# A change to a kernel

A Trainium2 kernel in raw Bass. Each change is traced through the code before it is run; then its result is given, and at the end why.

## The inputs

The reference program's inputs, by name, type and shape:

~~~text
x: float32 [3125, 256]
src: int32 [50000]
dst: int32 [50000]
edge_type_8: int32 [50000]
edge_weight: float32 [50000]
L0_gnn_weight: float32 [256, 256]
L0_gnn_bias: float32 [256]
L1_gnn_weight: float32 [8, 256, 256]
L1_gnn_bias: float32 [256]
~~~

## The kernel

This version passes the check below. Parts that the changes do not touch are left out, as marked.

~~~python
import concourse.bass as bass
from concourse import mybir
from contextlib import ExitStack
def gnn_kernel(nc, x, src, dst, etype, ew, w0, b0, w1, b1, out):
    f32, i32 = mybir.dt.float32, mybir.dt.int32
    bf16, f16, f32r = mybir.dt.bfloat16, mybir.dt.float16, mybir.dt.float32r
    ALU = mybir.AluOpType
    ACT = mybir.ActivationFunctionType
    ds = bass.ds
    P = 128
    N, D = x.shape
    E = src.shape[0]
    R = w1.shape[0]
    KC = D // P
    NB = -(-N // P)
    NFULL = N // P
    NREST = N - NFULL * P
    NP = NB * P
    EP = 125
    EC = E // EP
    CH = 2
    CCS = (200, 200, 110, 135, 155)
    NS = len(CCS)
    CC = max(CCS)
    G = 5
    OFF = [sum(CCS[0 if s < CH else CH:s]) for s in range(NS)]
    TGS = [-(-EP * c // P) for c in CCS]
    TS = [tg + NB - 1 for tg in TGS]
    T, TG = max(TS), max(TGS)
    MS = [sum(TS[:s]) for s in range(NS + 1)]
    GS = [sum(TGS[:s]) for s in range(NS + 1)]
    FR = 4
    SR = FR * G
    LAG = 4
    AH = 5
    OR = 10
    RF = 4
    RING = 4
    RR = 32
    ENDING = 20
    assert EP * EC == E and sum(CCS[:CH]) == EC == sum(CCS[CH:])
    assert all(c % G == 0 and EP * c % P and tg % RF == 0 and t % LAG == 0 and P < t <= 2 * P and RR < tg < 256
               for c, tg, t in zip(CCS, TGS, TS))
    BEHIND = (0, 8, 3, 3, 3)
    def at_step(m, c):
        return c * (TS[m] - ENDING) // CCS[m + 1]
    def columns_at(m, t):
        return [c for c in range(CCS[m + 1]) if at_step(m, c) == t]
    def every(m):
        return 4 if TS[m] > 190 else 2
    def chain(m):
        return every(m) * NB
    def place_step(m, j):
        first, last = chain(m) + 24, TS[m] - ENDING + 2
        return first + j * (last - first) // (PAIRS - 1)
    TU = 5
    SG = 8
    HR = 2
    TAIL = 28
    G1 = R // 2
    CP = 130
    CQ = CCS[0] - CP
    FIRST = [b * 9 // 2 for b in range(NB)]
    MORE = 45
    assert CP % G == 0 and MORE % G == 0 and FIRST[-1] < CP and NB == TU * TU
    def last_apart(s):
        return s == NS - 1
    def begins(s, k):
        return EP * CCS[s] * k // (NB - 1 if last_apart(s) else NB)
    def ends(s, k):
        return TS[s] if k == NB - 1 else begins(s, k + 1) // P + k + 1
    ENDED = [ends(NS - 1, k) for k in range(NB)]
    READY = [ends(CH - 1, k) for k in range(NB)]
    NEED = [[t - min(k for k in range(NB) if t < ends(s, k)) for t in range(TS[s])] for s in range(NS)]
    assert all(0 <= b - a <= 1 for n in NEED for a, b in zip(n, n[1:])) and all(n[-1] == tg - 1 for n, tg in zip(NEED, TGS))
    RANK_UNIT = 32768
    Q = 32
    PARTS = ((0, RANK_UNIT), (Q, P), (2 * Q, 1))
    KP = 3 * Q
    OTHER = 2.0 ** 20
    PAIRS = (NB + 1) // 2
    XP = ((0, 6), (6, 12), (12, 18), (18, NFULL))
    HELD = 20
    NSF = (5, 5, 2, 2, 2)
    EPS = 1e-5
    KEY_LOW = 16
    table0 = nc.dram_tensor("table0", [NP, D], f32, kind="Internal").ap()
    table1 = nc.dram_tensor("table1", [R * NP, D], f32, kind="Internal").ap()
    tables = (table0, table1)
    scattered = nc.dram_tensor("scattered", [P * T, 2], f32, kind="Internal").ap()
    back_rows = scattered.rearrange("(p t) k -> p (t k)", p=P)
    def col0(s):
        return CP + sum(CCS[1:s]) if s else 0
    ctx = ExitStack()
    with ctx:
        def sb(name, shape, dt=f32):
            return ctx.enter_context(nc.sbuf_tensor(name, shape, dt))
        at = {}
        def sb_under(name, shape, dt=f32):
            at[name] = -(-nc.sbuf_base // 32) * 32
            return sb(name, shape, dt)
        def sb_over(under, name, shape, dt, off=0):
            return nc.alloc_sbuf_tensor_at(name, shape, dt, offset=at[under] + off)
        def sem(name):
            return ctx.enter_context(nc.semaphore(name))
# ... lines 106 to 114 left out
        part = sb("part", [P, 1])
        ident = sb("ident", [P, P])
        ones = sb("ones", [P, P])
        zeros16 = sb("zeros16", [P, 2 * T], bf16)
# ... lines 119 to 135 left out
        ew_part = [sb_under(f"ew_part{k}", [EP, EC]) for k in range(3)]
# ... lines 137 to 177 left out
        at_tile = [sb(f"at_tile{k}", [P, 2, TG]) for k in range(2)]
        idx_T = sb("idx_T", [P, 2, P])
# ... lines 180 to 182 left out
        idx = [sb(f"idx{k}", [P, T], i32) for k in range(2)]
# ... lines 184 to 186 left out
        before = sb_over("rows", "before", [P, P], f32, off=HELD * D * 4)
# ... lines 188 to 215 left out
        bank = [ctx.enter_context(nc.psum_tensor(f"bank{i}", [P, 512], f32)) for i in range(8)]
        SB = (0, 1, 6)
        RANK = bank[7]
        def bank_h0(k):
            return bank[(5, 3)[k % 2]][:, 0:D].rearrange("p (k n) -> p k n", k=KC)
        def bank_t0(k):
            return bank[(4, 2)[k % 2]][:, 0:D]
        def ring_of(s):
            return (oh_p0, oh_f0) if s < CH else (oh_p, oh_f)
        def sorted_field(s, k):
            return bank[SB[k // 2]][:, k % 2 * TS[s]:(k % 2 + 1) * TS[s]]
        transposed = bank[1][:, 0:D].rearrange("p (k n) -> p k n", k=KC)
        def steps_of(s, h):
            return min(P, TS[s] - h * P)
        def index_steps(s, h):
            return bank[SB[0]][0:steps_of(s, h), h * P:(h + 1) * P]
        def index_tiles(s):
            return bank[SB[0]][:, 2 * P:2 * P + TGS[s]]
        def ring_rows(s):
            return rows1 if s >= CH else rows0
        def table_bank(q):
            return bank[5 + q % 2]
        def totals(s):
            return RANK[0:KP, 0:CCS[s]]
        def place_bank(s, j):
            return (bank[2] if s == 0 and j % 2 else RANK)[0:EP, :]
        def column(k):
            return RANK[0:KP, 320 + k:321 + k]
        def message_bank(m, t):
            pair = t // 2 + (MS[m] - MS[CH] if m >= CH else 0) // 2
            return bank[2 + pair % (3 if m == 1 else 4)][:, t % 2 * D:(t % 2 + 1) * D]
        def message_ring(m, t):
            if m in (1, CH) and t < RING:
                return RING
            return 6 if m == 1 else 2 * RING
# ... lines 251 to 287 left out
        s_sorted = sem("s_sorted")
        s_index = sem("s_index")
        s_decoded = sem("s_decoded")
        s_stats = [sem(f"s_stats{i}") for i in range(2)]
# ... lines 292 to 298 left out
        s_wlo = sem("s_wlo")
        s_mm = [sem(f"s_mm{i}") for i in range(2)]
        s_staged = sem("s_staged")
        s_stored0 = [sem(f"s_stored0_{k}") for k in range(2)]
        s_stored1 = [sem(f"s_stored1_{u}") for u in range(SG)]
        s_bankfree = sem("s_bankfree")
        s_agg = sem("s_agg")
        s_recip = sem("s_recip")
        s_idxstep = sem("s_idxstep")
        s_idxturned = sem("s_idxturned")
        s_idxT = sem("s_idxT")
        s_idxtile = sem("s_idxtile")
        s_rows = [sem(f"s_rows{u}") for u in range(RR)]
        s_ohm = sem("s_ohm")
        s_msg = sem("s_msg")
        s_acc = sem("s_acc")
        s_final = sem("s_final")
        s_out = sem("s_out")
        block = ctx.enter_context(nc.Block())
        @block.sync
        def _(sp):
            def edges(a):
                return a.rearrange("(p c) -> p c", p=EP)
            sp.dma_start(dst_i[:, :], edges(dst)).then_inc(s_dst, 16)
            sp.dma_start(src_i[:, :], edges(src)).then_inc(s_edges, 16)
# ... lines 324 to 327 left out
            x_blocks = x[0:NFULL * P, :].rearrange("(b p) d -> p b d", p=P)
            for k, (lo, hi) in enumerate(XP):
                sp.dma_start(x_sb[:, lo:hi, :], x_blocks[:, lo:hi, :]).then_inc(s_xpart[k], 16)
            sp.dma_start(w0_sb[:, :, :], w0.rearrange("(k p) d -> p k d", p=P)).then_inc(s_w, 16)
            sp.dma_start(bias1[:, :], b1.partition_broadcast(P)).then_inc(s_bias, 16)
# ... lines 333 to 369 left out
        def _(pool):
            allow = dict(allow_small_or_imprecise_dtypes=True)
            nc.gpsimd.iota(iota_p[:, :], pattern=[[1, P]], base=0, channel_multiplier=0, **allow)
            nc.gpsimd.iota(part[:, :], pattern=[[0, 1]], base=0, channel_multiplier=1, **allow)
# ... lines 374 to 379 left out
            nc.gpsimd.iota(iota_g16[:, :, :], pattern=[[1, P], [0, G]], base=0, channel_multiplier=0,
                           **allow).then_inc(s_const, 1)
            pool.wait_ge(s_zeroed, 32)
            pool.wait_ge(s_pay, 1)
            pool.nop(nofuse=True)
            for c in range(CQ):
                pool.indirect_dma_start(
                    out=scattered[:, :], out_offset=bass.IndirectOffsetOnAxis(ap=place[:, c:c + 1], axis=0),
                    in_=pay[:, c, :], in_offset=None).then_inc(s_scat, 16)
            pool.wait_ge(s_scat, 16 * CQ)
            pool.wait_ge(s_h[0], 2)
            pool.dma_start(back[:, :, :].rearrange("p t k -> p (t k)"), back_rows).then_inc(s_back, 16)
            for k in range(2):
                pool.wait_ge(s_stored0[k], (NB + 1 - k) // 2 * 16)
            def gathers(s, table):
                pool.wait_ge(s_index, s + 1)
                for t in range(TGS[s]):
                    g = GS[s] + t
                    if t % RF == 0:
                        before_t, m = t + RF - 1 - RR, s
                        if before_t < 0 and s not in (0, CH):
                            before_t, m = before_t + TGS[s - 1], s - 1
                        if before_t >= 0:
                            pool.wait_ge(s_msg, MS[m] + min(TS[m] - 1, before_t + NB - 1) + 1)
                        pool.nop(nofuse=True)
                    pool.indirect_dma_start(
                        out=ring_rows(s)[:, g % RR, :], out_offset=None, in_=table[:, :],
                        in_offset=bass.IndirectOffsetOnAxis(ap=idx[s % 2][:, t:t + 1], axis=0),
                    ).then_inc(s_rows[g % RR], 16)
            for s in range(CH):
                gathers(s, table0)
            for q in range(NB * G1 - SG, NB * G1):
                pool.wait_ge(s_stored1[q % SG], 16 * (q // SG + 1))
            for s in range(CH, NS):
                gathers(s, table1)
        @block.scalar
        def _(act):
# ... lines 417 to 420 left out
            def mean(b):
                nc.scalar.activation(x1_sb[:, b, :], x_sb[:, b, :], ACT.Identity, scale=-1.0 / D,
                                     accum_out=st_mean[:, b:b + 1]).then_inc(s_stats[0], 1)
            def deviation(b):
                nc.scalar.activation(x1_sb[:, b, :], x_sb[:, b, :], ACT.Square, bias=st_mean[:, b:b + 1],
                                     accum_out=st_sq[:, b:b + 1]).then_inc(s_stats[0], 1)
# ... lines 427 to 429 left out
            deviation(NFULL)
            for k, (lo, hi) in enumerate(XP):
                act.wait_ge(s_xpart[k], 16)
                for b in range(lo, hi):
                    mean(b)
                act.wait_ge(s_stats[0], 2 + lo + hi)
                for b in range(lo, hi):
                    deviation(b)
            act.wait_ge(s_stats[0], 2 * NB)
            nc.scalar.activation(st_std[:, :], st_sq[:, :], ACT.Sqrt, bias=eps_t[:, 0:1],
                                 scale=1.0 / D).then_inc(s_std[0], 1)
            def scaled_fields(s, group, r, cols):
                act.wait_ge(s_ohp, group + (col0(s) // G + 1))
                if s == 0:
                    fields = ((4, ew_part[2]),) if cols >= MORE else ((3, ew_part[1]), (4, ew_part[2]))
                elif s < CH:
                    fields = ((2, ew_part[0]), (3, ew_part[1]), (4, ew_part[2]))
                else:
                    fields = ((0, hi32[s % 2]), (1, lo32[s % 2]))
                places, into = ring_of(s)
                for v in range(G):
                    for k, f in fields:
                        last = nc.scalar.activation(into[k][:, r, :, v], places[:, r, :, v], ACT.Copy,
                                                    scale=f[:, cols + v:cols + v + 1])
                    last.then_inc(s_fieldready, 1)
            act.wait_ge(s_norm[0], 1)
            act.wait_ge(s_ewpart, 1)
            def table0_part(c):
                for b in range(NB):
                    k = b % TU
                    if c == FIRST[b]:
                        if b >= TU:
                            act.wait_ge(s_tp[0], b - TU + 1)
                        nc.scalar.activation(h0[:, k, :], x_sb[:, b, :], ACT.Relu, bias=shift[:, b:b + 1],
                                             scale=rstd[:, b:b + 1]).then_inc(s_h[0], 1)
                    if c == FIRST[b] + 11:
                        act.wait_ge(s_tp[0], b + 1)
                        if b >= TU:
                            act.wait_ge(s_mm[0], b - TU + 1)
                        nc.scalar.activation(hT0[:, k, :, :], bank_h0(b), ACT.Copy).then_inc(s_hT[0], 1)
                    if c == FIRST[b] + 24:
                        act.wait_ge(s_mm[0], b + 1)
                        if b > 1:
                            act.wait_ge(s_stored0[b % 2], b // 2 * 16)
                        nc.scalar.activation(stage0[:, b % 2, :], bank_t0(b), ACT.Copy).then_inc(s_staged, 1)
            for c in range(FIRST[-1] + 25):
                if c < CP and c % G == 0:
                    scaled_fields(0, c // G, c // G % FR, c)
                table0_part(c)
            def sort_group(s, c):
                scaled_fields(s, c // G, c // G % FR, c + (OFF[s] if s < CH else 0))
            def phase(m):
                for c in range(0, CCS[m + 1], G):
                    sort_group(m + 1, c)
            phase(0)
            act.wait_ge(s_w, 16 * (1 + KC))
            for k in range(KC):
                nc.scalar.activation(w1_hi[:, k, :, :], w1_sb[:, k, :, :], ACT.Copy).then_inc(s_whi, 1)
            x1_flat = x1_sb[:, :, :].rearrange("p b d -> p (b d)")
            def table_part(t):
                for k in range(NB):
                    if t == READY[k] + 6:
                        act.wait_ge(s_stats[1], k + 1)
                        nc.scalar.activation(st_std[:, k:k + 1], mv[:, k, 1:2], ACT.Sqrt,
                                             bias=eps_t[:, 0:1]).then_inc(s_std[1], 1)
                    if t == READY[k] + 10:
                        _, (off,) = nc.values_load_multi_w_load_instructions(
                            ready_off[0:1, k:k + 1], engines=[mybir.EngineType.Activation], min_val=0,
                            max_val=(NB - 1) * D,
                            skip_runtime_bounds_check_because="ready_off holds block numbers times D")
                        act.wait_ge(s_norm[1], k + 1)
                        if k >= HR:
                            act.wait_ge(s_tp[1], k + 1 - HR)
                        nc.scalar.activation(h_ring[:, k % HR, :], x1_flat[:, ds(off, D)], ACT.Relu,
                                             bias=shift[:, k:k + 1], scale=rstd[:, k:k + 1]).then_inc(s_h[1], 1)
                    if t == READY[k] + 15:
                        act.wait_ge(s_tp[1], k + 1)
                        if k >= HR:
                            act.wait_ge(s_mm[1], (k + 1 - HR) * G1)
                        nc.scalar.activation(hT_hi[:, k % HR, :, :], transposed, ACT.Copy).then_inc(s_hT[1], 1)
                    for g in range(G1):
                        if t == READY[k] + 21 + 2 * g:
                            q = k * G1 + g
                            act.wait_ge(s_mm[1], q + 1)
                            if q >= SG:
                                act.wait_ge(s_stored1[q % SG], 16 * (q // SG))
                            nc.scalar.activation(stage1[:, q % SG, :], table_bank(q)[:, :],
                                                 ACT.Copy).then_inc(s_bankfree, 1)
# ... lines 518 to 530 left out
        def _(dve):
            steps = [0]
            def step(ins):
                steps[0] += 1
                ins.then_inc(s_dve, 1)
                dve.wait_ge(s_dve, steps[0])
            V = nc.vector
            dve.sem_inc(s_acc, 1)
# ... lines 539 to 552 left out
            def chunk(a, s):
                return a[:, OFF[s]:OFF[s] + CCS[s]]
            def own(a, s):
                return a[:, 0:CCS[s]]
            def buckets(s):
                node = dst_i if s < CH else src_i
                step(V.tensor_scalar(own(tmp_i, s), chunk(node, s), 7, None, ALU.logical_shift_right))
                step(V.tensor_copy(own(bucket, s), own(tmp_i, s)))
            def keys(s):
                node, other = (dst_i, src_i) if s < CH else (src_i, dst_i)
                hi, lo = (hi16, lo16) if s < CH else (hi32, lo32)
                as_i = own(tmp_i, s)
                as_f, key_lo, key_hi, row_f = (own(a, s) for a in scratch)
                step(V.tensor_scalar(as_i, chunk(node, s), P - 1, None, ALU.bitwise_and))
                step(V.tensor_copy(key_lo, as_i))
                step(V.tensor_copy(row_f, chunk(other, s)))
                if s >= CH:
                    step(V.tensor_copy(as_f, chunk(type_i, s)))
                    step(V.scalar_tensor_tensor(row_f, as_f, float(NP), row_f, ALU.mult, ALU.add))
                step(V.tensor_copy(as_i, row_f))
                step(V.tensor_scalar(as_i, as_i, 4, None, ALU.logical_shift_right))
                step(V.tensor_copy(key_hi, as_i))
                step(V.scalar_tensor_tensor(as_f, key_hi, -float(KEY_LOW), row_f, ALU.mult, ALU.add))
                step(V.tensor_scalar(own(hi[s % 2], s), key_hi, 1.0, None, ALU.add))
                step(V.scalar_tensor_tensor(own(lo[s % 2], s), as_f, float(P), key_lo, ALU.mult, ALU.add))
            def first_half(s):
                return pos_acc[:, 0:CCS[s]]
            def both_halves(s):
                return pos_acc[:, 0:2 * CCS[s]]
            def masks(s, b):
                V.tensor_scalar(mask[:, b * CCS[s]:(b + 1) * CCS[s]], own(bucket, s), iota_p[0:EP, b:b + 1], None,
                                ALU.is_equal).then_inc(s_mask, 1)
            def count_ahead(s, piece=None):
                if piece in (None, 0):
                    dve.wait_ge(s_total, s + 1)
                    step(V.tensor_copy(own(in_column, s), totals(s)))
                if piece in (None, 1):
                    step(V.tensor_tensor_scan(own(ahead, s), own(in_column, s), own(in_column, s), 0.0, ALU.add, ALU.max))
            def counts(s):
                return ahead[0:NB, CCS[s] - 1:CCS[s]]
# ... lines 593 to 606 left out
            def take_places(s, j):
                dve.wait_ge(s_places, j + (s * PAIRS + 1))
                dve.wait_ge(s_min, j + s * PAIRS)
                acc = first_half(s) if j == PAIRS - 1 else both_halves(s)
                V.tensor_tensor(acc, acc, place_bank(s, j)[:, 0:CCS[s] if j == PAIRS - 1 else 2 * CCS[s]],
                                ALU.min).then_inc(s_min, 1)
            def block_edges(s, piece=None):
                count_ahead(s, piece)
                if piece in (None, 2):
                    V.tensor_scalar(diag[:, :], ident_q[:, :], counts(s), None, ALU.mult).then_inc(s_diag, 1)
            def rank_chain(s, u):
                if 1 <= u <= 3:
                    block_edges(s, u - 1)
                if u == 5:
                    order_keys(s, 0)
                if u == 8:
                    order_keys(s, 1)
                if 12 <= u <= 17:
                    begin_blocks(s, u - 12)
                if u in (21, 22):
                    step_tiles(s, u - 21)
# ... lines 628 to 663 left out
            def step_tiles(s, piece=None):
                k, n_steps = s % 3, TS[s]
                if piece in (None, 0):
                    dve.wait_ge(s_tilerow, s + 1)
                    V.tensor_scalar(tile_off[k][:, 0:n_steps], RANK[0:1, 0:n_steps], -float(D), float((NB - 1) * D), ALU.mult, ALU.min)
                    V.tensor_tensor(step_tile[:, 0:n_steps], iota_t16[0:1, 0:n_steps], RANK[0:1, T:T + n_steps], ALU.add)
                    for h in range(2):
                        n = steps_of(s, h)
                        last = V.tensor_scalar(tile_col[0:n, h:h + 1], RANK[0:n, 2 * T + h:2 * T + h + 1], part[0:n, 0:1],
                                               float(h * P), ALU.add, ALU.add)
                    if s in (CH - 1, NS - 1):
                        row, off = (done_row, done_off) if s == NS - 1 else (ready_row, ready_off)
                        V.tensor_scalar(row[:, :], RANK[0:1, 448:448 + NB], float(P), None, ALU.mult)
                        V.tensor_scalar(off[:, :], RANK[0:1, 448:448 + NB], float(D), None, ALU.mult)
                    step(last)
                if piece in (None, 1):
                    step(V.tensor_scalar(slot_off[k][:, 0:n_steps], step_tile[:, 0:n_steps], float(GS[s]), None, ALU.add))
                    for h in range(2):
                        n = steps_of(s, h)
                        V.tensor_scalar(at_tile[s % 2][0:n, h, 0:TGS[s]], iota_t16[0:n, 0:TGS[s]], tile_col[0:n, h:h + 1], None,
                                        ALU.is_equal)
                    step(V.tensor_scalar(slot_off[k][:, 0:n_steps], slot_off[k][:, 0:n_steps], RR - 1, D.bit_length() - 1,
                                         ALU.bitwise_and, ALU.logical_shift_left))
                    V.sem_inc(s_tileoff, 1)
# ... lines 688 to 704 left out
            def over_places(a, c):
                return a[:, c:c + G].rearrange("p (m g) -> p m g", m=1).broadcast_to(group_of)
            def sort_fields(s, c, group, r):
                places, into = ring_of(s)
                dve.wait_ge(s_sortfree, c + (G + col0(s)))
                V.tensor_tensor(places[:, r, :, :], iota_g16[0:EP, :, :], over_places(pos_p[s % 2], c),
                                ALU.is_equal).then_inc(s_ohp, 1)
                if s < CH:
                    dve.wait_ge(s_ohp, group + col0(s) // G + 1)
                    V.tensor_tensor(into[0][:, r, :, :], places[:, r, :, :], over_places(hi16[s % 2], c), ALU.mult)
                    V.tensor_tensor(into[1][:, r, :, :], places[:, r, :, :], over_places(lo16[s % 2], c), ALU.mult)
                if s == 0:
                    V.tensor_tensor(into[2][:, r, :, :], places[:, r, :, :], over_places(ew16[0], c), ALU.mult)
                    if c >= MORE:
                        V.tensor_tensor(into[3][:, r, :, :], places[:, r, :, :], over_places(ew16[1], c), ALU.mult)
            def sort_tile(s, c):
                V.tensor_scalar(oh_t[:, c % SR, 0:TS[s]], iota_t16[0:EP, 0:TS[s]], pos_t[s % 2][:, c:c + 1], None,
                                ALU.is_equal).then_inc(s_sortready, 1)
            def steps_wide(a, s):
                return a[:, 0:TS[s]]
            def decode_index(s):
                q = s % 2
                dec_i, dec_j = (steps_wide(dec[k], s).bitcast(i32) for k in (0, 1))
                dec_f, dec_g = steps_wide(dec[2], s), steps_wide(dec[3], s)
                dve.wait_ge(s_sorted, s + 1)
                step(V.tensor_copy(dec_g, sorted_field(s, 0)))
                step(V.scalar_tensor_tensor(dec_f, dec_g, float(KEY_LOW * P), sorted_field(s, 1), ALU.mult, ALU.add))
                if s == 0:
                    dve.wait_ge(s_back, 16)
                    step(V.tensor_tensor(dec_f, dec_f, back[:, :, 0], ALU.add))
                step(V.tensor_copy(dec_i, dec_f))
                step(V.tensor_scalar(dec_j, dec_i, 7, None, ALU.logical_shift_right))
                V.tensor_scalar(steps_wide(idx[q], s).bitcast(f32), dec_j, -float(KEY_LOW), 0.0, ALU.add,
                                ALU.max).then_inc(s_idxstep, 1)
            def turn_index(s):
                dve.wait_ge(s_idxturned, s + 1)
                for h in range(2):
                    last = V.tensor_copy(idx_T[0:steps_of(s, h), h, :], index_steps(s, h))
                last.then_inc(s_idxT, 1)
            def tile_index(s):
                dve.wait_ge(s_idxtile, s + 1)
                V.tensor_copy(idx[s % 2][:, 0:TGS[s]], index_tiles(s)).then_inc(s_index, 1)
            def decode_local(s):
                q = s % 2
                dec_i, dec_k = (steps_wide(dec[k], s).bitcast(i32) for k in (0, 3))
                dec_f, dec_g = steps_wide(dec[2], s), steps_wide(dec[3], s)
                at, weight = steps_wide(local[q], s), steps_wide(ew_s[q], s)
                step(V.tensor_scalar(dec_k, dec_i, P - 1, None, ALU.bitwise_and))
                step(V.tensor_copy(at, dec_k))
                step(V.tensor_scalar(dec_g, dec_f, 0.0, -2.0 * P, ALU.is_equal, ALU.mult))
                step(V.tensor_tensor(at, at, dec_g, ALU.add))
                if s < CH:
                    step(V.tensor_copy(dec_g, sorted_field(s, 2)))
                    step(V.tensor_tensor(dec_g, dec_g, sorted_field(s, 3), ALU.add))
                    step(V.tensor_tensor(weight, dec_g, sorted_field(s, 4), ALU.add))
                if s == 0:
                    step(V.tensor_tensor(weight, weight, back[:, :, 1], ALU.add))
                V.sem_inc(s_decoded, 1)
            def one_hot(s, t):
                slot = (MS[s] + t) % OR
                if s < CH:
                    V.tensor_scalar(oh_m[:, slot, :], iota_p[:, :], local[s % 2][:, t:t + 1],
                                    ew_s[s % 2][:, t:t + 1], ALU.is_equal, ALU.mult).then_inc(s_ohm, 1)
                else:
                    V.tensor_scalar(oh_m[:, slot, :], iota_p[:, :], local[s % 2][:, t:t + 1], None,
                                    ALU.is_equal).then_inc(s_ohm, 1)
            def offsets(s, t):
                _, got = nc.values_load_multi_w_load_instructions(
                    tile_off[s % 3][0:1, t:t + LAG], engines=[mybir.EngineType.DVE], min_val=0,
                    max_val=(NB - 1) * D, skip_runtime_bounds_check_because="step_tiles() clamps them")
                return got
            def accumulate(s, off, t):
                acc = (x1_sb if s < CH else agg1)[:, :, :].rearrange("p b d -> p (b d)")
                dve.wait_ge(s_acc, MS[s] + t + 1)
                V.tensor_tensor(acc[:, ds(off, D)], acc[:, ds(off, D)], message_bank(s, t), ALU.add).then_inc(s_acc, 1)
            def steps_of_phase(m, side=None, summed=None, after=None):
                for t in range(TS[m]):
                    back = (m, t - LAG) if t >= LAG else (m - 1, TS[m - 1] - LAG + t) if m not in (0, CH) else None
                    if back and t % LAG == 0:
                        got = offsets(*back)
                    if back and t % 2 == 0:
                        dve.wait_ge(s_msg, MS[back[0]] + back[1] + 2)
                    if m + 1 < NS:
# ... lines 788 to 803 left out
            def last_sums(m, summed=None):
                got = offsets(m, TS[m] - LAG)
                for u in range(LAG):
                    t = TS[m] - LAG + u
                    if u % 2 == 0:
                        dve.wait_ge(s_msg, MS[m] + t + 2)
                    accumulate(m, got[u], t)
                    if summed:
                        summed(t + 1)
            def rank_side(m, t):
                s, gap = m + 2, every(m)
                if t % gap == 1 and t // gap < NB:
                    masks(s, t // gap)
                if chain(m) <= t < chain(m) + 23:
                    rank_chain(s, t - chain(m))
                for j in range(PAIRS):
                    if t == place_step(m, j) + (3 if gap == 4 else 2):
                        take_places(s, j)
            def next_side(m, t):
                u = t - (TS[m] - ENDING)
                s = m + 1
                if u == BEHIND[s] + (3 if s < CH else 2):
                    decode_index(s)
                if u == (13 if s < CH else 9):
                    turn_index(s)
                if u == (14 if s < CH else 11):
                    decode_local(s)
                if u == (16 if s < CH else 13):
                    tile_index(s)
            def both_sides(m):
                def side(t):
                    if m + 2 < NS:
                        rank_side(m, t)
                    if m + 1 < NS:
                        next_side(m, t)
                return side
            def phase(m):
                if m + 2 < NS:
                    buckets(m + 2)
                steps_of_phase(m, side=both_sides(m))
                if m + 2 < NS:
                    keys(m + 2)
                    positions(m + 2)
# ... lines 847 to 859 left out
            positions(0)
            scattered_cols = slice(CP, CCS[0])
            V.tensor_copy(pay[:, :, 1], ew_f[:, scattered_cols])
            V.scalar_tensor_tensor(pay[:, :, 0], hi16[0][:, scattered_cols], float(KEY_LOW * P),
# ... lines 864 to 866 left out
            step(V.tensor_copy(ew16[0][:, :], ew_f[:, :]))
            V.tensor_copy(ew_part[0][:, :], ew16[0][:, :])
            step(V.tensor_tensor(ew_f[:, :], ew_f[:, :], ew16[0][:, :], ALU.subtract))
            step(V.tensor_copy(ew16[1][:, :], ew_f[:, :]))
            V.tensor_copy(ew_part[1][:, :], ew16[1][:, :])
            V.tensor_tensor(ew_part[2][:, :], ew_f[:, :], ew16[1][:, :], ALU.subtract).then_inc(s_ewpart, 1)
            dve.wait_ge(s_std[0], 1)
            step(V.reciprocal(rstd[:, :], st_std[:, :]))
            step(V.tensor_tensor(shift[:, :], st_mean[:, :], rstd[:, :], ALU.mult))
            V.sem_inc(s_norm[0], 1)
            def rank_part(c):
                if c == 1:
                    step_tiles(0)
                if c == 2:
                    buckets(1)
                if 3 <= c < 3 + NB:
                    masks(1, c - 3)
                if c == 32:
                    block_edges(1)
                if c == 42:
                    order_keys(1)
                if c == 52:
                    begin_blocks(1)
                if c == 62:
                    step_tiles(1)
                if c >= 74 and (c - 74) % 4 == 0 and (c - 74) // 4 < PAIRS:
                    take_places(1, (c - 74) // 4)
            dve.wait_ge(s_const, 3)
            for c in range(CP):
                if c % G == 0:
                    sort_fields(0, c, c // G, c // G % FR)
                sort_tile(0, c)
                rank_part(c)
            decode_index(0)
            turn_index(0)
            tile_index(0)
            decode_local(0)
            for u in range(AH):
                one_hot(0, u)
            keys(1)
            positions(1)
            dve.wait_ge(s_x1, 32)
            phase(0)
            x1_flat = x1_sb[:, :, :].rearrange("p b d -> p (b d)")
            def table_part(t):
                if t in (4, 8):
                    k = t // 4 - 1
                    dve.wait_ge(s_whi, k + 1)
                    V.tensor_tensor(w1_lo[:, k, :, :], w1_sb[:, k, :, :], w1_hi[:, k, :, :].bitcast(f32),
                                    ALU.subtract).then_inc(s_wlo, 1)
                for k in range(NB):
                    if t == READY[k] + LAG:
                        _, (off,) = nc.values_load_multi_w_load_instructions(
                            ready_off[0:1, k:k + 1], engines=[mybir.EngineType.DVE], min_val=0,
                            max_val=(NB - 1) * D,
                            skip_runtime_bounds_check_because="ready_off holds block numbers times D")
                        dve.wait_ge(s_acc, MS[1] + READY[k] + 1)
                        V.tensor_tensor(x1_flat[:, ds(off, D)], x1_flat[:, ds(off, D)], bias0[:, :],
                                        ALU.add).then_inc(s_biased, 1)
                        dve.wait_ge(s_biased, k + 1)
                        V.bn_stats(bn6[:, k, :], x1_flat[:, ds(off, D)]).then_inc(s_agg, 1)
                    if t == READY[k] + LAG + 1:
                        dve.wait_ge(s_agg, k + 1)
                        V.bn_aggr(mv[:, k, :], bn6[:, k, :]).then_inc(s_stats[1], 1)
                    if t == READY[k] + LAG + 6:
                        dve.wait_ge(s_std[1], k + 1)
                        V.reciprocal(rstd[:, k:k + 1], st_std[:, k:k + 1]).then_inc(s_recip, 1)
                    if t == READY[k] + LAG + 7:
                        dve.wait_ge(s_recip, k + 1)
                        V.scalar_tensor_tensor(shift[:, k:k + 1], mv[:, k, 0:1], -1.0, rstd[:, k:k + 1],
                                               ALU.mult, ALU.mult).then_inc(s_norm[1], 1)
                    if t == READY[k] + 19:
                        dve.wait_ge(s_hT[1], k + 1)
                        if k >= HR:
                            dve.wait_ge(s_mm[1], (k + 1 - HR) * G1)
                        V.tensor_tensor(hT_lo[:, k % HR, :, :], transposed, hT_hi[:, k % HR, :, :].bitcast(f32),
                                        ALU.subtract).then_inc(s_hlo, 1)
# ... lines 944 to 977 left out
        def _(pe):
            TE = nc.tensor
            pe.sem_inc(s_sortfree, SR)
            def count_block(s, b):
                if b == 0 and s:
                    pe.wait_ge(s_min, s * PAIRS)
                    pe.wait_ge(s_tileoff, s)
                pe.wait_ge(s_mask, s * NB + b + 1)
                last = TE.matmul(totals(s), tape[:, NB - 1 - b:NB - 1 - b + KP], mask[:, b * CCS[s]:(b + 1) * CCS[s]],
                                 start=(b == 0), stop=(b == NB - 1))
                if b == NB - 1:
                    last.then_inc(s_total, 1)
            def key_rows(s):
                pe.wait_ge(s_diag, s + 1)
                TE.matmul(RANK[0:NB, 208:208 + KP], ones[0:NB, 0:NB], diag[:, :], start=True,
                          stop=True).then_inc(s_keyrow, 1)
            def begin_blocks(s):
                pe.wait_ge(s_fewer, s + 1)
                kw = dict(start=True, stop=True)
                TE.matmul(column(0), lie_before[:, :], ones[0:NB, 0:1], **kw)
                TE.matmul(column(1), fewer[:, :], ones[0:NB, 0:1], **kw).then_inc(s_ordered, 1)
            def spread_places(s, j):
                bs = range(2 * j, min(2 * j + 2, NB))
                if j == 0:
                    pe.wait_ge(s_first, s + 1)
                    if s:
                        pe.wait_ge(s_tileoff, s + 1)
                    else:
                        pe.wait_ge(s_selw, 1)
                ahead_of = 2 if s == 0 else 1
                if j >= ahead_of:
                    pe.wait_ge(s_min, s * PAIRS + j + 1 - ahead_of)
                into, n_cols = place_bank(s, j), CCS[s]
                TE.matmul(into[:, 0:len(bs) * n_cols], rank_w[:, :], mask[:, bs[0] * n_cols:(bs[-1] + 1) * n_cols],
                          start=True, stop=False)
                for n, b in enumerate(bs):
                    last = TE.matmul(into[:, n * n_cols:(n + 1) * n_cols], sel_w[:, b, :], first16[:, 0:n_cols],
                                     start=False, stop=(n == len(bs) - 1))
                last.then_inc(s_places, 1)
            def step_tiles(s):
                pe.wait_ge(s_ended, s + 1)
                kw = dict(start=True, stop=True)
                TE.matmul(RANK[0:1, 0:TS[s]], part[0:NB, 0:1], ended[:, 0:TS[s]], **kw)
                TE.matmul(RANK[0:1, T:T + TS[s]], col_rank[0:NB, 0:1], ended[:, 0:TS[s]], **kw)
                for h in range(2):
                    n = steps_of(s, h)
                    TE.matmul(RANK[0:n, 2 * T + h:2 * T + h + 1], ended[:, h * P:h * P + n], col_rank[0:NB, 0:1], **kw)
                TE.matmul(RANK[0:1, 448:448 + NB], part[0:NB, 0:1], at_rank[:, :], **kw).then_inc(s_tilerow, 1)
            def turn_index(s):
                pe.wait_ge(s_idxstep, s + 1)
                steps = idx[s % 2][:, :].bitcast(f32)
                for h in range(2):
                    last = TE.transpose(index_steps(s, h), steps[:, h * P:h * P + steps_of(s, h)], ident[:, :])
                last.then_inc(s_idxturned, 1)
            def tile_index(s):
                pe.wait_ge(s_idxT, s + 1)
                for h in range(2):
                    n = steps_of(s, h)
                    last = TE.matmul(index_tiles(s), idx_T[0:n, h, :], at_tile[s % 2][0:n, h, 0:TGS[s]],
                                     start=(h == 0), stop=(h == 1))
                last.then_inc(s_idxtile, 1)
            def sort_edges(s, kind):
                for k in range(0, NSF[s], 2):
                    w = TS[s] * min(2, NSF[s] - k)
                    last = TE.matmul(bank[SB[k // 2]][:, 0:w], zeros16[0:EP, 0:P], zeros16[0:EP, 0:w],
                                     start=(kind == "open"), stop=(kind == "close"))
                if kind == "close":
                    last.then_inc(s_sorted, 1)
            def sort_column(s, c):
                pe.wait_ge(s_fieldready, c + (col0(s) + 1))
                pe.wait_ge(s_sortready, c + (col0(s) + 1))
                _, fields = ring_of(s)
                for k in range(NSF[s]):
                    last = TE.matmul(sorted_field(s, k), fields[k][:, c // G % FR, :, c % G], oh_t[:, c % SR, 0:TS[s]],
                                     start=False, stop=False)
                last.then_inc(s_sortfree, 1)
            rows_flat = [ring_rows(s)[:, :, :].rearrange("p r d -> p (r d)") for s in range(NS)]
            def slots(s, t):
                _, got = nc.values_load_multi_w_load_instructions(
                    slot_off[s % 3][0:1, t:t + LAG], engines=[mybir.EngineType.PE], min_val=0,
                    max_val=(RR - 1) * D, skip_runtime_bounds_check_because="step_tiles() masks them")
                return got
            def step_message(m, t, slot):
                pe.wait_ge(s_ohm, MS[m] + t + 1)
                if t == 0 or NEED[m][t] > NEED[m][t - 1]:
                    g = GS[m] + NEED[m][t]
                    pe.wait_ge(s_rows[g % RR], 16 * (g // RR + 1))
                if t % 2 == 0 and MS[m] + t >= message_ring(m, t):
                    pe.wait_ge(s_acc, MS[m] + t + 3 - message_ring(m, t))
                TE.matmul(message_bank(m, t), oh_m[:, (MS[m] + t) % OR, :], rows_flat[m][:, ds(slot, D)],
                          start=True, stop=True).then_inc(s_msg, 1)
            def phase(m, side=None):
                pe.wait_ge(s_decoded, m + 1)
                sort = m + 1 < NS
                if sort:
                    pe.wait_ge(s_index, m + 1)
                    sort_edges(m + 1, "open")
                for t in range(TS[m]):
                    if t % LAG == 0:
                        got = slots(m, t)
                    step_message(m, t, got[t % LAG])
                    if sort:
                        lag = BEHIND[m + 1]
                        for c in columns_at(m, t - lag):
                            sort_column(m + 1, c)
                        if t == TS[m] - ENDING + lag - 1:
                            sort_edges(m + 1, "close")
                        u = t - (TS[m] - ENDING)
                        if u == (11 if m + 1 < CH else 6):
                            turn_index(m + 1)
                        if u == (15 if m + 1 < CH else 10):
                            tile_index(m + 1)
                    if side:
                        side(t)
                    if m + 2 < NS:
                        ranks(m, t)
# ... lines 1094 to 1117 left out
            step_tiles(0)
            def table0_part(c):
                for b in range(NB):
                    if c == FIRST[b] + 4:
                        pe.wait_ge(s_h[0], b + 1)
                        if b > 1:
                            pe.wait_ge(s_hT[0], b - 1)
                        for j in range(KC):
                            last = TE.transpose(bank_h0(b)[:, j, :], h0[:, b % TU, j * P:(j + 1) * P], ident[:, :])
                        last.then_inc(s_tp[0], 1)
                    if c == FIRST[b] + 15:
                        pe.wait_ge(s_hT[0], b + 1)
                        if b > 1:
                            pe.wait_ge(s_staged, b - 1)
                        for j in range(KC):
                            last = TE.matmul(bank_t0(b), hT0[:, b % TU, j, :], w0_sb[:, j, :],
                                             start=(j == 0), stop=(j == KC - 1))
                        last.then_inc(s_mm[0], 1)
            for c in range(CP):
                sort_column(0, c)
                table0_part(c)
                if 4 <= c < 4 + NB:
                    count_block(1, c - 4)
                if c == 33:
                    key_rows(1)
                if c == 44:
                    begin_blocks(1)
                if c == 54:
                    step_tiles(1)
                if c >= 66 and (c - 66) % 4 == 0 and (c - 66) // 4 < PAIRS:
                    spread_places(1, (c - 66) // 4)
            for c in range(CP, FIRST[-1] + 16):
                table0_part(c)
            sort_edges(0, "close")
            turn_index(0)
            tile_index(0)
            phase(0)
            def table_part(t):
                for k in range(NB):
                    if t == READY[k] + 13:
                        pe.wait_ge(s_h[1], k + 1)
                        if k:
                            pe.wait_ge(s_hlo, k)
                        for j in range(KC):
                            last = TE.transpose(transposed[:, j, :], h_ring[:, k % HR, j * P:(j + 1) * P], ident[:, :])
                        last.then_inc(s_tp[1], 1)
                    half = t - READY[k] - 18
                    if 0 <= half < G1 * KC:
                        g, j = divmod(half, KC)
                        q = k * G1 + g
                        if half == 0:
                            pe.wait_ge(s_hlo, k + 1)
                        if j == 0 and q >= 2:
                            pe.wait_ge(s_bankfree, q - 1)
                        for v, (h, w) in enumerate(((hT_hi, w1_hi), (hT_hi, w1_lo), (hT_lo, w1_hi))):
                            last = TE.matmul(table_bank(q)[:, :], h[:, k % HR, j, :],
                                             w[:, j, 2 * g:2 * g + 2, :].rearrange("p r d -> p (r d)"),
                                             start=(j + v == 0), stop=(j == KC - 1 and v == 2))
                        if j == KC - 1:
                            last.then_inc(s_mm[1], 1)
# ... lines 1178 to 1184 left out
_INS = ['x', 'src', 'dst', 'edge_type_8', 'edge_weight', 'L0_gnn_weight', 'L0_gnn_bias', 'L1_gnn_weight', 'L1_gnn_bias']
_OUTS = [((3125, 256), 'float32')]
def kernel(**inputs):
# ... lines 1188 to 1193 left out
    for name in _INS:
        a = _np.ascontiguousarray(inputs[name])
        arrays[f"in_{name}_dram"] = a
        args.append(nc.dram_tensor(f"in_{name}_dram", a.shape, _mybir.dt.from_np(a.dtype), kind="ExternalInput").ap())
    for i, (shape, dtype) in enumerate(_OUTS):
        dt = _mybir.dt.from_np(_np.dtype(dtype))
        args.append(nc.dram_tensor(f"out_{i}_dram", shape, dt, kind="ExternalOutput").ap())
# ... lines 1201 to 1204 left out
~~~

## The check

Each version is built for the chip and then run in the instruction-level simulator with its race detector on. The run must end, and the outputs must be finite and agree with the reference within bounds. A version can fail by a data race, a semaphore race, a deadlock, NaN or inf, wrong values, a read of memory that it has not written, or a refusal by the build. The simulator fills memory that was never written with NaN and refuses most reads of bytes that still belong to an earlier tile.

## Change 1, to the kernel above

~~~diff
--- before.py
+++ after.py
@@ -60,9 +60,11 @@
     G1 = R // 2
     CP = 130
     CQ = CCS[0] - CP
-    FIRST = [b * 9 // 2 for b in range(NB)]
-    MORE = 45
-    assert CP % G == 0 and MORE % G == 0 and FIRST[-1] < CP and NB == TU * TU
+    FIRST = [4 + 4 * b for b in range(NB)]
+    FAST = 32
+    def middle_on_vector(c):
+        return c // G % 2 == 1
+    assert CP % G == 0 and FIRST[-1] + 25 <= CP and NB == TU * TU and FAST % RF == 0 and FAST + NB <= P
     def last_apart(s):
         return s == NS - 1
     def begins(s, k):
@@ -308,6 +310,10 @@
         s_idxturned = sem("s_idxturned")
         s_idxT = sem("s_idxT")
         s_idxtile = sem("s_idxtile")
+        s_fastturned = sem("s_fastturned")
+        s_fastT = sem("s_fastT")
+        s_fasttile = sem("s_fasttile")
+        s_fast = sem("s_fast")
         s_rows = [sem(f"s_rows{u}") for u in range(RR)]
         s_ohm = sem("s_ohm")
         s_msg = sem("s_msg")
@@ -392,9 +398,14 @@
             for k in range(2):
                 pool.wait_ge(s_stored0[k], (NB + 1 - k) // 2 * 16)
             def gathers(s, table):
-                pool.wait_ge(s_index, s + 1)
+                if s == 0:
+                    pool.wait_ge(s_fast, 1)
+                else:
+                    pool.wait_ge(s_index, s + 1)
                 for t in range(TGS[s]):
                     g = GS[s] + t
+                    if s == 0 and t == FAST:
+                        pool.wait_ge(s_index, 1)
                     if t % RF == 0:
                         before_t, m = t + RF - 1 - RR, s
                         if before_t < 0 and s not in (0, CH):
@@ -441,7 +452,7 @@
             def scaled_fields(s, group, r, cols):
                 act.wait_ge(s_ohp, group + (col0(s) // G + 1))
                 if s == 0:
-                    fields = ((4, ew_part[2]),) if cols >= MORE else ((3, ew_part[1]), (4, ew_part[2]))
+                    fields = ((4, ew_part[2]),) if middle_on_vector(cols) else ((3, ew_part[1]), (4, ew_part[2]))
                 elif s < CH:
                     fields = ((2, ew_part[0]), (3, ew_part[1]), (4, ew_part[2]))
                 else:
@@ -472,8 +483,8 @@
                         if b > 1:
                             act.wait_ge(s_stored0[b % 2], b // 2 * 16)
                         nc.scalar.activation(stage0[:, b % 2, :], bank_t0(b), ACT.Copy).then_inc(s_staged, 1)
-            for c in range(FIRST[-1] + 25):
-                if c < CP and c % G == 0:
+            for c in range(CP):
+                if c % G == 0:
                     scaled_fields(0, c // G, c // G % FR, c)
                 table0_part(c)
             def sort_group(s, c):
@@ -715,7 +726,7 @@
                     V.tensor_tensor(into[1][:, r, :, :], places[:, r, :, :], over_places(lo16[s % 2], c), ALU.mult)
                 if s == 0:
                     V.tensor_tensor(into[2][:, r, :, :], places[:, r, :, :], over_places(ew16[0], c), ALU.mult)
-                    if c >= MORE:
+                    if middle_on_vector(c):
                         V.tensor_tensor(into[3][:, r, :, :], places[:, r, :, :], over_places(ew16[1], c), ALU.mult)
             def sort_tile(s, c):
                 V.tensor_scalar(oh_t[:, c % SR, 0:TS[s]], iota_t16[0:EP, 0:TS[s]], pos_t[s % 2][:, c:c + 1], None,
@@ -741,9 +752,17 @@
                 for h in range(2):
                     last = V.tensor_copy(idx_T[0:steps_of(s, h), h, :], index_steps(s, h))
                 last.then_inc(s_idxT, 1)
+            def fast_index():
+                dve.wait_ge(s_fastturned, 1)
+                V.tensor_copy(idx_T[:, 0, :], index_steps(0, 0)).then_inc(s_fastT, 1)
+                dve.wait_ge(s_fasttile, 1)
+                V.tensor_copy(idx[0][:, 0:FAST], index_tiles(0)[:, 0:FAST]).then_inc(s_fast, 1)
+                dve.wait_ge(s_idxturned, 1)
+                V.tensor_copy(idx_T[0:steps_of(0, 1), 1, :], index_steps(0, 1)).then_inc(s_idxT, 1)
             def tile_index(s):
+                lo = 0 if s else FAST
                 dve.wait_ge(s_idxtile, s + 1)
-                V.tensor_copy(idx[s % 2][:, 0:TGS[s]], index_tiles(s)).then_inc(s_index, 1)
+                V.tensor_copy(idx[s % 2][:, lo:TGS[s]], index_tiles(s)[:, lo:]).then_inc(s_index, 1)
             def decode_local(s):
                 q = s % 2
                 dec_i, dec_k = (steps_wide(dec[k], s).bitcast(i32) for k in (0, 3))
@@ -898,9 +917,9 @@
                 sort_tile(0, c)
                 rank_part(c)
             decode_index(0)
-            turn_index(0)
+            fast_index()
+            decode_local(0)
             tile_index(0)
-            decode_local(0)
             for u in range(AH):
                 one_hot(0, u)
             keys(1)
@@ -1029,11 +1048,21 @@
                 for h in range(2):
                     last = TE.transpose(index_steps(s, h), steps[:, h * P:h * P + steps_of(s, h)], ident[:, :])
                 last.then_inc(s_idxturned, 1)
+            def fast_index():
+                pe.wait_ge(s_idxstep, 1)
+                steps = idx[0][:, :].bitcast(f32)
+                TE.transpose(index_steps(0, 0), steps[:, 0:P], ident[:, :]).then_inc(s_fastturned, 1)
+                pe.wait_ge(s_fastT, 1)
+                TE.matmul(index_tiles(0)[:, 0:FAST], idx_T[:, 0, :], at_tile[0][:, 0, 0:FAST], start=True,
+                          stop=True).then_inc(s_fasttile, 1)
+                pe.wait_ge(s_fast, 1)
+                TE.transpose(index_steps(0, 1), steps[:, P:P + steps_of(0, 1)], ident[:, :]).then_inc(s_idxturned, 1)
             def tile_index(s):
                 pe.wait_ge(s_idxT, s + 1)
+                lo = 0 if s else FAST
                 for h in range(2):
                     n = steps_of(s, h)
-                    last = TE.matmul(index_tiles(s), idx_T[0:n, h, :], at_tile[s % 2][0:n, h, 0:TGS[s]],
+                    last = TE.matmul(index_tiles(s)[:, lo:], idx_T[0:n, h, :], at_tile[s % 2][0:n, h, lo:TGS[s]],
                                      start=(h == 0), stop=(h == 1))
                 last.then_inc(s_idxtile, 1)
             def sort_edges(s, kind):
@@ -1146,10 +1175,8 @@
                     step_tiles(1)
                 if c >= 66 and (c - 66) % 4 == 0 and (c - 66) // 4 < PAIRS:
                     spread_places(1, (c - 66) // 4)
-            for c in range(CP, FIRST[-1] + 16):
-                table0_part(c)
             sort_edges(0, "close")
-            turn_index(0)
+            fast_index()
             tile_index(0)
             phase(0)
             def table_part(t):
~~~

### Trace

1. Hunks in order.
   - Constants: `FIRST` becomes `4 + 4 * b`; `MORE` goes; `FAST = 32` and `middle_on_vector` are added, with new asserts.
   - Semaphores: `s_fastturned`, `s_fastT`, `s_fasttile`, `s_fast`.
   - Pool: `gathers(0)` starts on `s_fast` and waits for `s_index` at t = 32.
   - Activation: field 3 is chosen by group parity; the table-0 loop is `range(CP)`.
   - Vector: field 3 by parity; `fast_index` replaces `turn_index(0)`; `tile_index(0)` covers columns from 32; `decode_local(0)` moves before it.
   - PE: `fast_index`, a narrower `tile_index(0)`, and the trailing `table0_part` loop removed. Memory touched by `fast_index` and `tile_index(0)`: `idx[0]`, `idx_T`, `at_tile[0]`, `ident`, bank 0.

2. Sizes. N = 3125 gives NB = 25. TGS[0] = ceil(25000/128) = 196 and TS[0] = 220. `index_steps(0, 0)` is bank 0 columns 0:128 on 128 partitions, `index_steps(0, 1)` is 128:256 on 92 partitions, and `index_tiles(0)` is 256:452. FIRST runs 4, 8, ..., 100. Asserts: 130 % 5 = 0, 100+25 = 125 <= 130, 25 = 5*5, 32 % 4 = 0, 32+25 = 57 <= 128. All hold.

3. Does any table-0 work fall outside the shortened loops? For b = 24, Activation acts at c = 100, 111 and 124; PE at 104 and 115. Both loops reach 129. Every b still gets its `s_h`, `s_tp`, `s_hT`, `s_mm` and `s_staged` increment, so the removed loop takes no wait with it.

4. Can the tighter spacing deadlock? The tightest wait is PE's product b at c = FIRST[b]+15, `s_staged >= b-1`. Stage b-2 is issued by Activation at FIRST[b-2]+24 = FIRST[b]+16, one column later than PE.
   - Take b = 10: PE stands at c = 59 needing Activation at c = 60. Activation first needs fields group 60, so Vector's `sort_fields` at 60 with `s_sortfree >= 65`. The initial 20 means 45 PE columns; PE has issued 60. Met.
   - Vector must finish columns below 60. `begin_blocks(1)` at 52 is paired with PE's at 44, already issued; its body is left out.
   - Stage 8 waits `s_mm[0] >= 9`, issued by PE at 36+15 = 51. h0 of b = 13 at c = 56 waits `s_tp[0] >= 9`, PE at 40. hT0 of b = 11 at c = 59 waits `s_tp[0] >= 12`, PE at 52, and `s_mm[0] >= 7`. All earlier.

5. The other PE wait: transpose b at FIRST[b]+4 needs `s_hT[0] >= b-1`, hT0 of b-2, at Activation column FIRST[b]+3. That hT0 needs PE's transpose b-2 at FIRST[b]-4. No cycle. `spread_places(1, j)` at PE column 66+4j waits for Vector's `take_places(1, j-1)` at 70+4j; Vector gets there with PE columns about 15 behind, independent of Activation's table work. At the end, stage 24 at c = 124 needs PE's 115, whose staged wait (24, stage 23 minus one, b = 22) is met at c = 116. Correction to that count: for b = 24 the wait is `s_staged >= 23`, hence stage 22 at 92+24 = 116. It is still before 124.

6. Are the table-0 rings safe? h0 slot reuse waits `s_tp[0]`, hT0 slot reuse waits `s_mm[0]`, stage slots wait `s_stored0`; `bank_h0` writes wait for `s_hT[0]`, `bank_t0` for `s_staged`. The guards are counts independent of FIRST. Banks 2 to 5 stay disjoint from sort banks 0, 1, 6 and RANK 7. Pool's `s_h[0] >= 2` still means h0 of blocks 0 and 1.

7. Field 3: is each slot written once per group, and by a producer PE waits for? Groups 0, 2, ... 24: Activation writes it from `ew_part[1]` before `last.then_inc(s_fieldready, 1)`. Groups 1, 3, ... 25: Vector writes it in `sort_fields`, before `sort_tile(0, c)` raises `s_sortready`. PE's `sort_column` waits for both. FR = 4 is even, so slots 0 and 2 are always Activation's, 1 and 3 Vector's during s = 0. Reuse goes through `s_sortfree`, then `s_ohp`. Vector at group 1 (c = 5) reads `ew16[1]`, completed by `step`. Activation now reads `ew_part[1]` past column 45; the producer covers all columns before `s_ewpart`, and s = 1 reads this tile later still (columns 200 on). `ew_part` is allocated for overlays that are left out; nothing printed writes it in this interval.

8. Is the first half enough for tiles 0 to 31? A tile's steps are t to t + NB-1, so tile 31 ends at step 55, below 128. Half 1 has tile at least 128-24 = 104, so it would add zero. `at_tile[0][:, 0, 0:32]` is written by Vector in `step_tiles(0)` followed by `step(...)`, long before `s_fastT`. `idx_T[:, 0, :]` is fully written on 128 partitions.

9. The handshake on `idx[0]` and bank 0:
   - Vector writes steps, `s_idxstep` = 1; PE transposes columns 0:128, `s_fastturned`.
   - Vector copies to `idx_T`, `s_fastT`; PE multiplies into bank 0 columns 256:288, `s_fasttile`.
   - Vector overwrites `idx[0][:, 0:32]`, `s_fast`. The transpose that read those columns is complete.
   - PE waits `s_fast` and transposes columns 128:220, still floats, into 92 partitions; `s_idxturned`. Vector copies half 1, `s_idxT`.
   - PE waits `s_idxT`, multiplies columns 32:196 in two halves; `s_idxtile`; Vector copies them, `s_index`.
   Each side holds bank 0 alone. The Trainium skill's PSUM page says two engines on one bank and quadrant collide even at different addresses; `pe.wait_ge(s_fast, 1)` is what keeps the second transpose away from Vector's read.

10. Do cleared bits harm the narrowed accumulation? By that page `start` clears the bank's bits, not data. The half-0 product starts, half 1 adds onto the same 164 columns, and nothing else in bank 0 is mid-group. The fast result has been copied out already.

11. `decode_local(0)` now runs while PE computes `tile_index(0)`. It reads fields 2, 3 (bank 1) and 4 (bank 6); PE touches bank 0. PE's `phase(0)` waits `s_decoded >= 1` and `s_index >= 1` before `sort_edges(1, "open")` rewrites 0, 1 and 6. `decode_local` waits on nothing from PE.

12. Pool. At t = 0 it waits `s_fast`, then the nop. Columns 0 to 31 of `idx[0]` are ready. Vector's later write covers 32:196, disjoint bytes. At t = 28, before_t = -1, no wait; at t = 32 it waits `s_index >= 1`, then `s_msg >= 28`. Ring slots 0 to 31 are filled once before. `s_rows` counts are unchanged.
   Can early gathers overwrite something in `rows0`? Between `s_fast` and `s_index` the newly exposed readers use `idx`, `idx_T`, `at_tile`, `ident`, each a plain `sb` allocation. `decode_local` could already overlap gathers before. The table is complete through `s_stored0`, which also implies all staging reads of banks 2 and 4 ended.

13. Counts and legality. Each new semaphore gets one increment and is waited at 1; `s_idxturned`, `s_idxT`, `s_idxtile`, `s_index` each get one increment for s = 0, so s = 1 waits for 2 correctly. New operands are fp32 transposes and products into PSUM, and Vector copies PSUM to SBUF. Slicing an AP again, as in `index_tiles(0)[:, lo:]`, matches the form `place_bank(s, j)[:, 0:...]`. `MORE` has no remaining printed use.

14. Forecast. No fault follows from the printed lines. The riskiest new access is the early overwrite of `idx[0][:, 0:32]` with Pool reading it while the second half is unfinished; `dve.wait_ge(s_fasttile, 1)`, `pool.wait_ge(s_fast, 1)` at t = 0 and `pool.wait_ge(s_index, 1)` at t = 32 close it. The remaining doubt lies in left-out overlays and helper bodies. The version is expected to pass.

Verdict before the run: it passes the check (chance of passing: 89 in 100).

### Result

The version passed the check. It also gave the right result on a Trainium2 chip.

## Why change 1 passed

A near version failed with a data race:

~~~text
PsumBankConflict: PSUM bank conflict (core 0): DVE READ(bank0) and the earlier PE WRITE(bank0) both use PSUM bank 0, partitions 0-31, and nothing orders them: the earlier instruction is PE instruction #900 and engine DVE is only synchronized with PE instructions through #899.
Prior Instruction I-19926 :  PE Matmult out=[dt.float32@bank0_set+128:[[512, 92], [1, 128]]] in=[dt.float32@ident_set:[[128, 128], [1, 128]], dt.float32@idx0_set+128:[[220, 128], [1, 92]]] start_tensor_calc=True stop_tensor_calc=True is_transpose=True tile_size=(128, 128) tile_position=(0, 0)  update:S[s_idxturned]++1
[cut]
~~~

From that version to this one:

~~~diff
--- before.py
+++ after.py
@@ -756,8 +756,8 @@
                 dve.wait_ge(s_fastturned, 1)
                 V.tensor_copy(idx_T[:, 0, :], index_steps(0, 0)).then_inc(s_fastT, 1)
+                dve.wait_ge(s_fasttile, 1)
+                V.tensor_copy(idx[0][:, 0:FAST], index_tiles(0)[:, 0:FAST]).then_inc(s_fast, 1)
                 dve.wait_ge(s_idxturned, 1)
                 V.tensor_copy(idx_T[0:steps_of(0, 1), 1, :], index_steps(0, 1)).then_inc(s_idxT, 1)
-                dve.wait_ge(s_fasttile, 1)
-                V.tensor_copy(idx[0][:, 0:FAST], index_tiles(0)[:, 0:FAST]).then_inc(s_fast, 1)
             def tile_index(s):
                 lo = 0 if s else FAST
@@ -1053,8 +1053,9 @@
                 steps = idx[0][:, :].bitcast(f32)
                 TE.transpose(index_steps(0, 0), steps[:, 0:P], ident[:, :]).then_inc(s_fastturned, 1)
-                TE.transpose(index_steps(0, 1), steps[:, P:P + steps_of(0, 1)], ident[:, :]).then_inc(s_idxturned, 1)
                 pe.wait_ge(s_fastT, 1)
                 TE.matmul(index_tiles(0)[:, 0:FAST], idx_T[:, 0, :], at_tile[0][:, 0, 0:FAST], start=True,
                           stop=True).then_inc(s_fasttile, 1)
+                pe.wait_ge(s_fast, 1)
+                TE.transpose(index_steps(0, 1), steps[:, P:P + steps_of(0, 1)], ident[:, :]).then_inc(s_idxturned, 1)
             def tile_index(s):
                 pe.wait_ge(s_idxT, s + 1)
~~~

The easiest place to break is bank 0, where Vector now reads the first half while PE still has a second transpose to issue. The deciding rule is from the Trainium skill's PSUM page: TensorE writing and VectorE reading one bank and quadrant at once collide, even at disjoint columns.

In this version PE issues `TE.transpose(index_steps(0, 1), ...)` only after `pe.wait_ge(s_fast, 1)`. Vector raises `s_fast` on its second copy, so by then both of its copies out of bank 0 have completed. Vector then waits for `s_idxturned` before it reads the new columns, and PE's `tile_index(0)` waits for `s_idxT`. The two engines take strict turns.

The near version issued both transposes back to back. Vector waited only for `s_fastturned`, raised by the first. The message fits: Vector is synchronized through PE instruction #899, while the conflicting write is #900. That write goes to `bank0_set+128`, 92 partitions by 128 columns, and updates `s_idxturned`, so it is the second transpose. The reader is not named; likely it is `V.tensor_copy(idx_T[:, 0, :], index_steps(0, 0))`. It reads columns 0 to 127, disjoint from 128 to 255, so the bank and not the bytes makes the conflict.

The trace in hindsight. Step 9 decided it: it follows each turn on bank 0 and names `pe.wait_ge(s_fast, 1)` as the guard, which is what the near version lacked.

Step 5 has one false figure, "(24, stage 23 minus one, b = 22)": for b = 24 the wait `s_staged >= b-1` is 23, met by stage 22 at 92 + 24 = 116. The same step corrects it.

Steps 4, 7 and 12 left doubts on the body of `begin_blocks`, the overlays on `ew_part`, and the placing of `rows0`, all left out. The passing run settles these for the simulator, and the chip's right result is separate evidence for the chip.

To carry over. When a PSUM hand-over is split in parts that share one bank and quadrant, check that the writing engine's next part waits for the reader's last copy from that bank, or that the reader waits for every part before its first copy, even where the columns are disjoint.
